# Moving the two FFN residual additions and the time-mix residual addition from the vector engine to GpSimd in the pipelined hybrid-layer kernel

A Trainium2 kernel in raw Bass, reviewed for correctness before it was run.

## The reference

~~~python
import numpy as np
import jax
import jax.numpy as jnp
def _softmax(x, axis=-1):
    return jax.nn.softmax(x, axis=axis)
def _gelu(x):
    return jax.nn.gelu(x, approximate=True)
def _silu(x):
    return jax.nn.silu(x)
def _sigmoid(x):
    return jax.nn.sigmoid(x)
def _layernorm(x, axis=-1, eps=1e-05):
    m = jnp.mean(x, axis=axis, keepdims=True)
    v = jnp.var(x, axis=axis, keepdims=True)
    return (x - m) / jnp.sqrt(v + eps)
def _scatter_add(tgt, idx, src, axis=0):
    return tgt.at[idx].add(src)
def _segment_sum(src, seg, n):
    return jax.ops.segment_sum(src, seg, n)
kernel_name = 'mk_hybrid_d1_jaxref_r8_a91dd8'
def setup_inputs(seed: int=0):
    np.random.seed(seed)
    _w = jnp.asarray
    def _L0_attn_a_setup():
        import jax, jax.numpy as jnp
        import numpy as np
        import math
        HIDDEN = 128
        NUM_LAYERS = 24
        INIT_RANGE = 0.02
        key = jax.random.key(seed)
        k1, k2 = jax.random.split(key)
        B, S, H = (4, 512, HIDDEN)
        hidden_states = jax.random.normal(k1, (B, S, H), dtype=jnp.float32)
        std = INIT_RANGE / math.sqrt(2.0 * NUM_LAYERS * H)
        W_q = jax.random.normal(k2, (H, H), dtype=jnp.float32) * std
        return {'hidden_states': hidden_states, 'W_q': W_q}
    _L0_attn_a_in = _L0_attn_a_setup()
    def _L0_attn_b_setup():
        import jax, jax.numpy as jnp
        import numpy as np
        B, T, C = (8, 256, 128)
        NL, LID = (12, 1)
        H = 4 * C
        def _ln(x, g, b):
            m = x.mean(-1, keepdims=True)
            v = ((x - m) ** 2).mean(-1, keepdims=True)
            return (x - m) * jax.lax.rsqrt(v + 1e-05) * g + b
        def _shift(x):
            return jnp.pad(x, ((0, 0), (1, 0), (0, 0)))[:, :-1]
        def _wkv(time_decay, time_first, k, v):
            w = -jnp.exp(time_decay)
            kt = jnp.moveaxis(k, 1, 0)
            vt = jnp.moveaxis(v, 1, 0)
            Bb, Cc = (k.shape[0], k.shape[2])
            init = (jnp.zeros((Bb, Cc), k.dtype), jnp.zeros((Bb, Cc), k.dtype), jnp.full((Bb, Cc), -1e+38, k.dtype))
            def step(carry, kv_t):
                aa, bb, pp = carry
                kk, vv = kv_t
                ww = time_first + kk
                p = jnp.maximum(pp, ww)
                e1 = jnp.exp(pp - p)
                e2 = jnp.exp(ww - p)
                out = (e1 * aa + e2 * vv) / (e1 * bb + e2)
                ww2 = pp + w
                p2 = jnp.maximum(ww2, kk)
                e1b = jnp.exp(ww2 - p2)
                e2b = jnp.exp(kk - p2)
                return ((e1b * aa + e2b * vv, e1b * bb + e2b, p2), out)
            _, out = jax.lax.scan(step, init, (kt, vt))
            return jnp.moveaxis(out, 0, 1)
        key = jax.random.key(seed)
        ks = jax.random.split(key, 8)
        f = lambda i, shape: 0.02 * jax.random.normal(ks[i], shape, jnp.float32)
        r01 = LID / (NL - 1)
        r10 = 1.0 - LID / NL
        h = np.arange(C, dtype=np.float64)
        decay = (-5 + 8 * (h / (C - 1)) ** (0.7 + 1.3 * r01)).astype(np.float32)
        zig = np.array([(i + 1) % 3 - 1 for i in range(C)]) * 0.5
        tfirst = (np.ones(C) * np.log(0.3) + zig).astype(np.float32)
        xpos = h / C
        tmk = (xpos ** r10).astype(np.float32)
        tmv = (xpos ** r10 + 0.3 * r01).astype(np.float32)
        tmr = (xpos ** (0.5 * r10)).astype(np.float32)
        cm = (xpos ** r10).astype(np.float32)
        return dict(x=jax.random.normal(ks[0], (B, T, C), jnp.float32), ln1_g=jnp.ones(C, jnp.float32), ln1_b=jnp.zeros(C, jnp.float32), ln2_g=jnp.ones(C, jnp.float32), ln2_b=jnp.zeros(C, jnp.float32), time_decay=jnp.asarray(decay), time_first=jnp.asarray(tfirst), time_mix_k=jnp.asarray(tmk), time_mix_v=jnp.asarray(tmv), time_mix_r=jnp.asarray(tmr), att_Wk=f(1, (C, C)), att_Wv=f(2, (C, C)), att_Wr=f(3, (C, C)), att_Wo=f(4, (C, C)), cm_k=jnp.asarray(cm), cm_r=jnp.asarray(cm), ffn_Wk=f(5, (H, C)), ffn_Wr=f(6, (C, C)), ffn_Wv=f(7, (C, H)))
    _L0_attn_b_in = _L0_attn_b_setup()
    def _L0_ffn_setup():
        import jax, jax.numpy as jnp
        import numpy as np
        B, S, D, F, E = (2, 256, 128, 512, 8)
        LN_EPS = 1e-05
        def _xavier(key, shape, fan_in, fan_out):
            a = np.sqrt(6.0 / (fan_in + fan_out))
            return jax.random.uniform(key, shape, jnp.float32, -a, a)
        key = jax.random.key(seed)
        ks = jax.random.split(key, 8)
        tgt = jax.random.normal(ks[0], (B, S, D), jnp.float32)
        router_w = _xavier(ks[1], (E, D), D, E)
        router_b = jnp.zeros((E,), jnp.float32)
        w1 = _xavier(ks[2], (E, D, F), D, F)
        b1 = jnp.zeros((E, F), jnp.float32)
        w2 = _xavier(ks[3], (E, F, D), F, D)
        b2 = jnp.zeros((E, D), jnp.float32)
        gamma = jnp.ones((D,), jnp.float32)
        beta = jnp.zeros((D,), jnp.float32)
        return {'tgt': tgt, 'router_w': router_w, 'router_b': router_b, 'w1': w1, 'b1': b1, 'w2': w2, 'b2': b2, 'gamma': gamma, 'beta': beta}
    _L0_ffn_in = _L0_ffn_setup()
    _d = {'L0_attn_a_hidden_states': _L0_attn_a_in['hidden_states'], 'L0_attn_a_W_q': _L0_attn_a_in['W_q'], 'L0_attn_b_ln1_g': _L0_attn_b_in['ln1_g'], 'L0_attn_b_ln1_b': _L0_attn_b_in['ln1_b'], 'L0_attn_b_ln2_g': _L0_attn_b_in['ln2_g'], 'L0_attn_b_ln2_b': _L0_attn_b_in['ln2_b'], 'L0_attn_b_time_decay': _L0_attn_b_in['time_decay'], 'L0_attn_b_time_first': _L0_attn_b_in['time_first'], 'L0_attn_b_time_mix_k': _L0_attn_b_in['time_mix_k'], 'L0_attn_b_time_mix_v': _L0_attn_b_in['time_mix_v'], 'L0_attn_b_time_mix_r': _L0_attn_b_in['time_mix_r'], 'L0_attn_b_att_Wk': _L0_attn_b_in['att_Wk'], 'L0_attn_b_att_Wv': _L0_attn_b_in['att_Wv'], 'L0_attn_b_att_Wr': _L0_attn_b_in['att_Wr'], 'L0_attn_b_att_Wo': _L0_attn_b_in['att_Wo'], 'L0_attn_b_cm_k': _L0_attn_b_in['cm_k'], 'L0_attn_b_cm_r': _L0_attn_b_in['cm_r'], 'L0_attn_b_ffn_Wk': _L0_attn_b_in['ffn_Wk'], 'L0_attn_b_ffn_Wr': _L0_attn_b_in['ffn_Wr'], 'L0_attn_b_ffn_Wv': _L0_attn_b_in['ffn_Wv'], 'L0_ffn_router_w': _L0_ffn_in['router_w'], 'L0_ffn_router_b': _L0_ffn_in['router_b'], 'L0_ffn_w1': _L0_ffn_in['w1'], 'L0_ffn_b1': _L0_ffn_in['b1'], 'L0_ffn_w2': _L0_ffn_in['w2'], 'L0_ffn_b2': _L0_ffn_in['b2'], 'L0_ffn_gamma': _L0_ffn_in['gamma'], 'L0_ffn_beta': _L0_ffn_in['beta']}
    _x0 = _d['L0_attn_a_hidden_states']
    _d['L0_attn_a_hidden_states'] = jax.random.normal(jax.random.fold_in(jax.random.key(seed), 1), (8, 512, 128), dtype=_x0.dtype)
    del _x0
    return _d
def reference(L0_attn_a_hidden_states, L0_attn_a_W_q, L0_attn_b_ln1_g, L0_attn_b_ln1_b, L0_attn_b_ln2_g, L0_attn_b_ln2_b, L0_attn_b_time_decay, L0_attn_b_time_first, L0_attn_b_time_mix_k, L0_attn_b_time_mix_v, L0_attn_b_time_mix_r, L0_attn_b_att_Wk, L0_attn_b_att_Wv, L0_attn_b_att_Wr, L0_attn_b_att_Wo, L0_attn_b_cm_k, L0_attn_b_cm_r, L0_attn_b_ffn_Wk, L0_attn_b_ffn_Wr, L0_attn_b_ffn_Wv, L0_ffn_router_w, L0_ffn_router_b, L0_ffn_w1, L0_ffn_b1, L0_ffn_w2, L0_ffn_b2, L0_ffn_gamma, L0_ffn_beta):
    def _L0_attn_a_ref(hidden_states, W_q):
        import jax, jax.numpy as jnp
        import numpy as np
        import math
        HIDDEN = 128
        NUM_LAYERS = 24
        INIT_RANGE = 0.02
        q = jnp.einsum('bsh,oh->bso', hidden_states, W_q)
        pre_attn = jnp.einsum('bso,bto->bst', q, hidden_states)
        attention = jnp.einsum('bst,bth->bsh', pre_attn, hidden_states)
        return attention
    def _L0_attn_b_ref(x, ln1_g, ln1_b, ln2_g, ln2_b, time_decay, time_first, time_mix_k, time_mix_v, time_mix_r, att_Wk, att_Wv, att_Wr, att_Wo, cm_k, cm_r, ffn_Wk, ffn_Wr, ffn_Wv):
        import jax, jax.numpy as jnp
        import numpy as np
        B, T, C = (8, 256, 128)
        NL, LID = (12, 1)
        H = 4 * C
        def _ln(x, g, b):
            m = x.mean(-1, keepdims=True)
            v = ((x - m) ** 2).mean(-1, keepdims=True)
            return (x - m) * jax.lax.rsqrt(v + 1e-05) * g + b
        def _shift(x):
            return jnp.pad(x, ((0, 0), (1, 0), (0, 0)))[:, :-1]
        def _wkv(time_decay, time_first, k, v):
            w = -jnp.exp(time_decay)
            kt = jnp.moveaxis(k, 1, 0)
            vt = jnp.moveaxis(v, 1, 0)
            Bb, Cc = (k.shape[0], k.shape[2])
            init = (jnp.zeros((Bb, Cc), k.dtype), jnp.zeros((Bb, Cc), k.dtype), jnp.full((Bb, Cc), -1e+38, k.dtype))
            def step(carry, kv_t):
                aa, bb, pp = carry
                kk, vv = kv_t
                ww = time_first + kk
                p = jnp.maximum(pp, ww)
                e1 = jnp.exp(pp - p)
                e2 = jnp.exp(ww - p)
                out = (e1 * aa + e2 * vv) / (e1 * bb + e2)
                ww2 = pp + w
                p2 = jnp.maximum(ww2, kk)
                e1b = jnp.exp(ww2 - p2)
                e2b = jnp.exp(kk - p2)
                return ((e1b * aa + e2b * vv, e1b * bb + e2b, p2), out)
            _, out = jax.lax.scan(step, init, (kt, vt))
            return jnp.moveaxis(out, 0, 1)
        xa = _ln(x, ln1_g, ln1_b)
        xx = _shift(xa)
        xk = xa * time_mix_k + xx * (1 - time_mix_k)
        xv = xa * time_mix_v + xx * (1 - time_mix_v)
        xr = xa * time_mix_r + xx * (1 - time_mix_r)
        k = jnp.einsum('btc,oc->bto', xk, att_Wk)
        v = jnp.einsum('btc,oc->bto', xv, att_Wv)
        r = jnp.einsum('btc,oc->bto', xr, att_Wr)
        rwkv = jax.nn.sigmoid(r) * _wkv(time_decay, time_first, k, v)
        x = x + jnp.einsum('bto,co->btc', rwkv, att_Wo)
        xc = _ln(x, ln2_g, ln2_b)
        xx2 = _shift(xc)
        xk2 = xc * cm_k + xx2 * (1 - cm_k)
        xr2 = xc * cm_r + xx2 * (1 - cm_r)
        kk = jnp.square(jax.nn.relu(jnp.einsum('btc,hc->bth', xk2, ffn_Wk)))
        kv = jnp.einsum('bth,ch->btc', kk, ffn_Wv)
        rkv = jax.nn.sigmoid(jnp.einsum('btc,oc->bto', xr2, ffn_Wr)) * kv
        return x + rkv
    def _L0_ffn_ref(tgt, router_w, router_b, w1, b1, w2, b2, gamma, beta):
        import jax, jax.numpy as jnp
        import numpy as np
        B, S, D, F, E = (2, 256, 128, 512, 8)
        LN_EPS = 1e-05
        def _xavier(key, shape, fan_in, fan_out):
            a = np.sqrt(6.0 / (fan_in + fan_out))
            return jax.random.uniform(key, shape, jnp.float32, -a, a)
        logits = jnp.einsum('bsd,ed->bse', tgt, router_w) + router_b
        rw = jax.nn.softmax(logits, axis=-1)
        rw = jnp.zeros_like(rw).at[..., 0].set(1.0)
        h = jax.nn.relu(jnp.einsum('bsd,edf->besf', tgt, w1) + b1[None, :, None, :])
        eo = jnp.einsum('besf,efd->besd', h, w2) + b2[None, :, None, :]
        tgt2 = jnp.einsum('besd,bse->bsd', eo, rw)
        x = tgt + tgt2
        mean = jnp.mean(x, axis=-1, keepdims=True)
        var = jnp.mean(jnp.square(x - mean), axis=-1, keepdims=True)
        return (x - mean) * jax.lax.rsqrt(var + LN_EPS) * gamma + beta
    x = L0_attn_a_hidden_states
    x = x + _L0_attn_a_ref(_layernorm(x, axis=-1), L0_attn_a_W_q)
    x = x + _L0_ffn_ref(_layernorm(x, axis=-1), L0_ffn_router_w, L0_ffn_router_b, L0_ffn_w1, L0_ffn_b1, L0_ffn_w2, L0_ffn_b2, L0_ffn_gamma, L0_ffn_beta)
    x = x + _L0_attn_b_ref(_layernorm(x, axis=-1), L0_attn_b_ln1_g, L0_attn_b_ln1_b, L0_attn_b_ln2_g, L0_attn_b_ln2_b, L0_attn_b_time_decay, L0_attn_b_time_first, L0_attn_b_time_mix_k, L0_attn_b_time_mix_v, L0_attn_b_time_mix_r, L0_attn_b_att_Wk, L0_attn_b_att_Wv, L0_attn_b_att_Wr, L0_attn_b_att_Wo, L0_attn_b_cm_k, L0_attn_b_cm_r, L0_attn_b_ffn_Wk, L0_attn_b_ffn_Wr, L0_attn_b_ffn_Wv)
    x = x + _L0_ffn_ref(_layernorm(x, axis=-1), L0_ffn_router_w, L0_ffn_router_b, L0_ffn_w1, L0_ffn_b1, L0_ffn_w2, L0_ffn_b2, L0_ffn_gamma, L0_ffn_beta)
    return x
_drawn_inputs = setup_inputs
def setup_inputs(seed=0):
    import zlib
    import numpy as np
    out = dict(_drawn_inputs(seed))
    spreads = {'L0_attn_b_ln1_g': (1.0, 0.6),
     'L0_attn_b_ln1_b': (0.0, 0.8),
     'L0_attn_b_ln2_g': (1.0, 0.6),
     'L0_attn_b_ln2_b': (0.0, 0.8),
     'L0_ffn_router_b': (0.0, 0.1),
     'L0_ffn_b1': (0.0, 0.1),
     'L0_ffn_b2': (0.0, 0.1),
     'L0_ffn_gamma': (1.0, 0.2),
     'L0_ffn_beta': (0.0, 0.1)}
    factors = {'L0_attn_b_time_decay': 8.0,
     'L0_attn_b_time_first': 8.0,
     'L0_attn_b_time_mix_k': 8.0,
     'L0_attn_b_time_mix_v': 8.0,
     'L0_attn_b_time_mix_r': 8.0,
     'L0_attn_b_att_Wk': 8.0,
     'L0_attn_b_att_Wv': 8.0,
     'L0_attn_b_att_Wr': 8.0,
     'L0_attn_b_att_Wo': 8.0,
     'L0_attn_b_cm_k': 8.0,
     'L0_attn_b_cm_r': 8.0,
     'L0_attn_b_ffn_Wk': 8.0,
     'L0_attn_b_ffn_Wr': 8.0,
     'L0_attn_b_ffn_Wv': 8.0}
    for name, (base, spread) in spreads.items():
        noise = np.random.default_rng([zlib.crc32(name.encode()), seed]).standard_normal(out[name].shape)
        drawn = base * np.exp(spread * noise) if base else spread * noise
        out[name] = jnp.asarray(drawn.astype(out[name].dtype))
    for name, factor in factors.items():
        out[name] = (out[name] * factor).astype(out[name].dtype)
    return out
~~~

## The kernel before

This version passed the check below.

Parts that the change does not touch are left out, as marked.

~~~python
from contextlib import ExitStack
import concourse.bass as bass
from concourse import mybir
from concourse.alu_op_type import AluOpType as ALU
F32 = mybir.dt.float32
ACT = mybir.ActivationFunctionType
P = 128
EPS = 1e-5
MIN_LOG = -1e38
STAGES = 4
QUIET_UNTIL = 2
WARM_UP = 16
DMA = 16
VECTORS = ["ln1_g", "ln1_b", "ln2_g", "ln2_b", "decay", "first", "mix_k", "mix_v", "mix_r", "cm_k", "cm_r", "b2"]
class At:
    def __init__(self, values, offset, active=True, quiet=False):
        self.values, self.offset, self.active, self.quiet = values, offset, active, quiet
        self.done, self.before = values[1][offset + 1], values[1][offset]
        self.looped = not isinstance(self.before, int)
        self.later = self.looped or self.before > 0
        self.first = not self.later
    def count(self, more=0, each=1):
# ... lines 23 to 30 left out
def hybrid_layer(nc, hidden, w_q, w1, w2, b1, wk, wv, wr, wo, f_wk, f_wr, f_wv, vectors, gamma, beta, out):
    B, T, C = hidden.shape
    J = T // P
    H = w1.shape[1] // P
    assert C == P and f_wk.shape[1] == H * P
    with ExitStack() as ctx:
        def sb(name, shape):
            return ctx.enter_context(nc.sbuf_tensor(name, shape, F32))
        def sem(name):
            return ctx.enter_context(nc.semaphore(name))
# ... lines 41 to 51 left out
        VEC = sb("VEC", [P, len(VECTORS)])
        GAMMA = sb("GAMMA", [P, C])
        BETA = sb("BETA", [P, J, C])
        IDENT = sb("IDENT", [P, P])
        ONE = sb("ONE", [P, 1])
        WDEC = sb("WDEC", [P, 1])
        WEXP = sb("WEXP", [P, 1])
        WROW = sb("WROW", [P, T])
        K_EPS, K_NEG, K_RSQRT = (sb(n, [P, 2 * J]) for n in ("K_EPS", "K_NEG", "K_RSQRT"))
# ... lines 61 to 63 left out
        banks = [ctx.enter_context(nc.psum_tensor(f"bank{n}", [P, T], F32)) for n in range(8)]
# ... lines 65 to 69 left out
        f2_banks = {"T": banks[0], "h": [banks[4], banks[2], banks[1], banks[0]], "z": banks[4]}
        loaded = {n: sem("loaded_" + n) for n in ("first", "ffn", "tmix", "cmix")}
        const_ready = sem("const_ready")
        ident_ready = sem("ident_ready")
# ... lines 74 to 95 left out
        class Ffn:
            def __init__(self, n, x, x_ready, y_out, out_used, banks):
                self.bank_T, self.bank_h, self.bank_z = banks["T"], banks["h"], banks["z"]
                self.z_rows = self.bank_z[:].rearrange("p (j c) -> p j c", j=J)
                self.x, self.x_ready = x, x_ready
                self.norm, self.znorm = Norm(n + "_y"), Norm(n + "_z", "scale only")
                self.xb, self.xb_ready = rows(n + "_xb"), sem(n + "_xb_ready")
                self.y, self.y_ready = rows(n + "_y"), sem(n + "_y_ready")
                self.yT_psum, self.yT_ready = sem(n + "_yT_psum"), sem(n + "_yT_ready")
# ... lines 105 to 110 left out
                self.zg, self.zg_ready = rows(n + "_zg"), sem(n + "_zg_ready")
                self.out, self.out_ready = y_out, sem(n + "_out_ready")
                self.out_used = out_used
        X0, x0_loaded = rows("X0"), sem("x0_loaded")
# ... lines 115 to 117 left out
        XNT = cols("XNT")
# ... lines 119 to 122 left out
        X2, X3, X4 = rows("X2"), rows("X3"), rows("X4")
        x2_kept = sem("x2_kept")
        stored = sem("stored")
        nt = Norm("tmix", "twice")
        X2K = rows("X2K")
        back_half, back_ready = sem("back_half"), sem("back_ready")
        N, n_ready = rows("N"), sem("n_ready")
# ... lines 130 to 154 left out
        o_psum = sem("o_psum")
        U1, u1_ready = rows("U1"), sem("u1_ready")
        X2U, x2u_ready = rows("X2U"), sem("x2u_ready")
        ncm = Norm("cmix")
        NC, nc_ready = rows("NC"), sem("nc_ready")
# ... lines 160 to 173 left out
        KVS, kvs_ready = cols("KVS"), sem("kvs_ready")
        x3_ready = sem("x3_ready")
        f1 = Ffn("f1", X1, x1_ready, X2, [(x2_kept, DMA), (n_ready, 1)], f1_banks)
        f2 = Ffn("f2", X3, x3_ready, X4, [(stored, DMA)], f2_banks)
        x2_ready, x4_ready = f1.out_ready, f2.out_ready
        def each_iteration(engines, body, after_first=None, dma_counts=()):
            first, last = STAGES, B
            stages = lambda values, i: [
                At(values, -s, i is None or 0 <= i - s < B, i is not None and not QUIET_UNTIL <= i < B + STAGES - 1 - QUIET_UNTIL)
                for s in range(STAGES)]
            span = range(-STAGES, 2)
            def numbers(i):
                return {each: {k: max(0, min(i + k, B)) * each for k in span} for each in (1, DMA)}
            for i in range(first):
                body(*stages(numbers(i), i))
                if i == 0 and after_first is not None:
                    after_first()
            with engines.Fori(first, last) as i:
                def held(value, name):
                    register = engines.alloc_register(name)
                    engines.reg_mov(register, value)
                    return engines.snap(register)
                registers = {1: {k: held(i + k, f"n{k + STAGES}") for k in range(-STAGES + 1, 2)}}
                registers[DMA] = {k: held((i + k) * DMA, f"dma{k + STAGES}") for k in dma_counts}
                body(*stages(registers, None))
            for i in range(last, B + STAGES - 1):
# ... lines 200 to 202 left out
        def _(sp):
# ... lines 204 to 206 left out
            def load_x0(b):
                if b.later:
                    sp.wait_ge(x1_ready, b.before)
                sp.dma_start(X0[:], of(x0_dram, b)).then_inc(x0_loaded, DMA)
            @step
            def keep_x2(b):
                sp.wait_ge(x2_ready, b.done)
                if b.later:
                    sp.wait_ge(x2u_ready, b.before)
                sp.dma_start(X2K[:], X2[:]).then_inc(x2_kept, DMA)
            @step
            def store(b):
                sp.wait_ge(x4_ready, b.done)
                sp.dma_start(of(out_dram, b), X4[:]).then_inc(stored, DMA)
            def of(dram, b):
                return dram[bass.ds(b.count() * T, T), :].rearrange("(j p) c -> p j c", p=P)
            def iteration(s0, s1, s2, s3):
                load_x0(s0)
                keep_x2(s2)
                store(s3)
            def weights():
                sp.dma_start(Wq[:], w_q).then_inc(loaded["first"], 16)
                sp.dma_start(VEC[:], vectors).then_inc(loaded["first"], 16)
                sp.dma_start(W1[:], w1).then_inc(loaded["ffn"], 16)
                sp.dma_start(B1[:], b1).then_inc(loaded["ffn"], 16)
                sp.dma_start(W2[:], w2.rearrange("(f p) c -> p f c", p=P)).then_inc(loaded["ffn"], 16)
                sp.dma_start(GAMMA[:], gamma).then_inc(loaded["ffn"], 16)
                sp.dma_start(BETA[:].rearrange("p j c -> p (j c)"), beta).then_inc(loaded["ffn"], 16)
                for t, d in ((Wk, wk), (Wv, wv), (Wr, wr), (Wo, wo)):
                    sp.dma_start(t[:], d).then_inc(loaded["tmix"], 16)
                sp.dma_start(FWk[:], f_wk).then_inc(loaded["cmix"], 16)
                sp.dma_start(FWr[:], f_wr).then_inc(loaded["cmix"], 16)
                sp.dma_start(FWv[:], f_wv.rearrange("(f p) c -> p f c", p=P)).then_inc(loaded["cmix"], 16)
            each_iteration(sp, iteration, after_first=weights)
            sp.wait_ge(stored, DMA * B)
        @block.gpsimd
        def _(pool):
            pool.memset(K_EPS[:], EPS).then_inc(const_ready, 1)
            pool.memset(K_NEG[:], -1.0).then_inc(const_ready, 1)
            pool.memset(K_RSQRT[:], -0.5).then_inc(const_ready, 1)
            pool.memset(ONE[:], 1.0).then_inc(const_ready, 1)
            pool.memset(IDENT[:], 0.0).then_inc(const_ready, 1)
            pool.wait_ge(const_ready, 5)
            pool.affine_select(out=IDENT[:], in_=IDENT[:], compare_op=ALU.not_equal, fill=1.0, base=0,
                               pattern=[[-1, P]], channel_multiplier=1).then_inc(ident_ready, 1)
            pool.memset(XA[:, 0:1], 0.0).then_inc(pads_ready, 1)
            pool.memset(XC[:, 0:1], 0.0).then_inc(pads_ready, 1)
            pool.memset(AB[:, :, 0:1], 0.0).then_inc(pads_ready, 1)
            pool.memset(PP[:, 0:1], MIN_LOG).then_inc(pads_ready, 1)
            @step
            def scale(b, n, users, with_bias=True):
                pool.wait_ge(n.mv_ready, b.done)
                for s in users:
                    if b.later:
                        pool.wait_ge(s, b.before)
                pool.tensor_tensor(n.ve[:, 0:J], n.mv[:, :, 1], K_EPS[:, 0:J], ALU.add).then_inc(n.ve_ready, 1)
                if with_bias:
                    pool.tensor_tensor(n.nm[:], n.mv[:, :, 0], K_NEG[:, 0:J], ALU.mult)
                pool.wait_ge(n.ve_ready, b.done)
                pool.tensor_tensor(n.rs[:, 0:J], n.ve[:, 0:J], K_RSQRT[:, 0:J], ALU.pow).then_inc(n.rs_ready, 1)
                if with_bias:
                    pool.wait_ge(n.rs_ready, b.done)
                    pool.tensor_tensor(n.nb[:], n.nm[:], n.rs[:, 0:J], ALU.mult).then_inc(n.nb_ready, 1)
            @step
            def scale_twice(b, n):
                pool.wait_ge(n.mv_ready, b.done)
                if b.later:
                    pool.wait_ge(back_ready, b.before)
                if b.later:
                    pool.wait_ge(n_ready, b.before)
                pool.tensor_tensor(n.ve[:, J:], n.mv[:, :, 1], K_EPS[:, 0:J], ALU.add).then_inc(n.ve_ready, 1)
                pool.tensor_tensor(n.nm[:], n.mv[:, :, 0], K_NEG[:, 0:J], ALU.mult)
                pool.wait_ge(n.ve_ready, b.done)
                pool.tensor_tensor(n.tmp[:], n.ve[:, J:], K_EPS[:, 0:J], ALU.mult).then_inc(n.tmp_ready, 1)
                pool.wait_ge(n.tmp_ready, b.done)
                pool.tensor_tensor(n.ve[:, 0:J], n.mv[:, :, 1], n.tmp[:], ALU.add).then_inc(n.q_ready, 1)
                pool.wait_ge(n.q_ready, b.done)
                pool.tensor_tensor(n.rs[:], n.ve[:], K_RSQRT[:], ALU.pow).then_inc(n.rs_ready, 1)
                pool.wait_ge(n.rs_ready, b.done)
                pool.tensor_tensor(n.nb[:], n.nm[:], n.rs[:, 0:J], ALU.mult).then_inc(n.nb_ready, 1)
            @step
            def back_scale(b, n):
                pool.wait_ge(n.rs_ready, b.done)
                if b.later:
                    pool.wait_ge(u1_ready, b.before)
                pool.tensor_tensor(n.tmp[:], n.ve[:, 0:J], n.rs[:, 0:J], ALU.mult).then_inc(back_half, 1)
                pool.wait_ge(back_half, b.done)
                pool.tensor_tensor(n.back[:], n.tmp[:], n.rs[:, J:], ALU.mult).then_inc(back_ready, 1)
            def iteration(s0, s1, s2, s3):
                scale(s0, na, [xn_ready])
                scale(s1, f1.znorm, [f1.out_ready], with_bias=False)
                scale(s2, ncm, [nc_ready])
                scale_twice(s1, nt)
                scale(s3, f2.znorm, [f2.out_ready], with_bias=False)
                back_scale(s1, nt)
                scale(s0, f1.norm, [f1.y_ready])
                scale(s2, f2.norm, [f2.y_ready])
            each_iteration(pool, iteration)
        @block.vector
        def _(dve):
            v = nc.vector
            @step
            def stats(b, n, src, src_ready, each=1):
                dve.wait_ge(src_ready, b.count(1, each))
                if b.later:
                    dve.wait_ge(n.mv_ready, b.before)
                for j in range(J):
                    last = v.bn_stats(n.stats[:, j, :], src[:, j, :])
                last.then_inc(n.stats_done, 1)
            @step
            def mean_var(b, n, scale_ready):
                if b.later:
                    dve.wait_ge(scale_ready, b.before)
                dve.wait_ge(n.stats_done, b.done)
                v.memset(n.carry[:], 0.0)
                for j in range(J):
                    last = v.bn_aggr(n.mv[:, j, :], n.stats[:, j, :])
                last.then_inc(n.mv_ready, 1)
            @step
            def attn_out(b):
                dve.wait_ge(attn_psum, b.done)
                if b.later:
                    dve.wait_ge(f1.y_ready, b.before)
                if b.later:
                    dve.wait_ge(f1.xb_ready, b.before)
                v.tensor_tensor(X1[:], bank_aA[:].rearrange("p (j c) -> p j c", j=J), X0[:], ALU.add).then_inc(x1_ready, 1)
            @step
            def ffn_residual(b, f):
                if b.first:
                    dve.wait_ge(loaded["ffn"], 5 * DMA)
                dve.wait_ge(f.x_ready, b.done)
                if b.later:
                    dve.wait_ge(f.out_ready, b.before)
                v.tensor_tensor(f.xb[:], f.x[:], BETA[:], ALU.add).then_inc(f.xb_ready, 1)
            @step
            def ffn_gain(b, f):
                if b.first:
                    dve.wait_ge(loaded["ffn"], 5 * DMA)
                dve.wait_ge(f.znorm.mv_ready, b.done)
                if b.later:
                    dve.wait_ge(f.out_ready, b.before)
                for j in range(J):
                    last = v.scalar_tensor_tensor(f.zg[:, j, :], f.z_rows[:, j, :], f.znorm.mv[:, j, 0:1], GAMMA[:],
                                                  ALU.subtract, ALU.mult)
                last.then_inc(f.zg_ready, 1)
            @step
            def ffn_out(b, f):
                dve.wait_ge(f.znorm.rs_ready, b.done)
                dve.wait_ge(f.zg_ready, b.done)
                dve.wait_ge(f.xb_ready, b.done)
                for s, each in f.out_used:
                    if b.later:
                        dve.wait_ge(s, b.count(0, each))
                for j in range(J):
                    last = v.scalar_tensor_tensor(f.out[:, j, :], f.zg[:, j, :], f.znorm.rs[:, j:j + 1], f.xb[:, j, :],
                                                  ALU.mult, ALU.add)
                last.then_inc(f.out_ready, 1)
            @step
            def change(b, x, x_ready, diff, diff_ready, diff_used):
                dve.wait_ge(x_ready, b.done)
                for s in diff_used:
                    if b.later:
                        dve.wait_ge(s, b.before)
                v.tensor_tensor(diff[:], x[:, 1:], x[:, 0:T], ALU.subtract).then_inc(diff_ready, 1)
            @step
            def mix(b, x, diff, diff_ready, weight, dst, dst_ready, dst_used):
                dve.wait_ge(diff_ready, b.done)
                if b.later:
                    dve.wait_ge(dst_used, b.before)
                v.scalar_tensor_tensor(dst[:], diff[:], vec(weight), x[:, 0:T], ALU.mult, ALU.add).then_inc(dst_ready, 1)
            @step
            def running_max(b):
                dve.wait_ge(k_psum, b.done)
                if b.later:
                    dve.wait_ge(diff_ready, b.before)
                v.tensor_tensor_scan(PP[:, 1:], WROW[:], bank_k[:], MIN_LOG, ALU.add, ALU.max).then_inc(pp_ready, 1)
            @step
            def differences(b):
                dve.wait_ge(pp_ready, b.done)
                if b.later:
                    dve.wait_ge(low_ready, b.before)
                if b.later:
                    dve.wait_ge(high_ready, b.before)
                v.scalar_tensor_tensor(DIFF[:, 0, :], PP[:, 0:T], WDEC[:], bank_k[:], ALU.add, ALU.subtract)
                v.scalar_tensor_tensor(DIFF[:, 1, :], bank_k[:], vec("first"), PP[:, 0:T],
                                       ALU.add, ALU.subtract).then_inc(diff_ready, 1)
            @step
            def exponents_low(b):
                dve.wait_ge(diff_ready, b.done)
                if b.later:
                    dve.wait_ge(ea_ready, b.before)
                v.tensor_scalar(LOW[:], DIFF[:], 0.0, None, ALU.min).then_inc(low_ready, 1)
            @step
            def exponents_high(b):
                dve.wait_ge(diff_ready, b.done)
                if b.later:
                    dve.wait_ge(eb_ready, b.before)
                v.tensor_scalar(HIGH[:], DIFF[:], 0.0, None, ALU.max).then_inc(high_ready, 1)
            @step
# ... lines 406 to 416 left out
                    dve.wait_ge(nd_ready, b.before)
                v.tensor_tensor(EA[:, 1, :], EA[:, 2, :], bank_v[:], ALU.mult).then_inc(m2_ready, 1)
            @step
            def denominator_sum(b):
                dve.wait_ge(ea_ready, b.done)
                dve.wait_ge(eb_ready, b.done)
                if b.later:
                    dve.wait_ge(m1_ready, b.before)
                v.tensor_tensor_scan(AB[:, 1, 1:], EA[:, 0, :], EB[:, 0, :], 0.0, ALU.mult, ALU.add).then_inc(b_ready, 1)
            @step
            def numerator_sum(b):
                dve.wait_ge(ev_ready, b.done)
                dve.wait_ge(ea_ready, b.done)
                if b.later:
                    dve.wait_ge(m1_ready, b.before)
                v.tensor_tensor_scan(AB[:, 0, 1:], EA[:, 0, :], EV[:], 0.0, ALU.mult, ALU.add).then_inc(ab_ready, 1)
            @step
            def weighted(b):
                dve.wait_ge(b_ready, b.done)
                dve.wait_ge(ab_ready, b.done)
                if b.later:
                    dve.wait_ge(nd_ready, b.before)
                v.tensor_tensor(M1[:], AB[:, :, 0:T], EB[:, 1:2, :].broadcast_to([P, 2, T]), ALU.mult).then_inc(m1_ready, 1)
            @step
            def with_current(b):
                dve.wait_ge(m1_ready, b.done)
                dve.wait_ge(m2_ready, b.done)
                if b.later:
                    dve.wait_ge(rw_ready, b.before)
                if b.later:
                    dve.wait_ge(dn_ready, b.before)
                v.tensor_tensor(ND[:], M1[:], EA[:, 1:3, :], ALU.add).then_inc(nd_ready, 1)
            @step
            def gate_sum(b):
                dve.wait_ge(nd_ready, b.done)
                dve.wait_ge(er_ready, b.done)
                if b.later:
                    dve.wait_ge(ld_ready, b.before)
                v.scalar_tensor_tensor(DN[:], ER[:], 1.0, ND[:, 1, :], ALU.add, ALU.mult).then_inc(dn_ready, 1)
            @step
            def gate_log(b):
                dve.wait_ge(ld_ready, b.done)
                if b.later:
                    dve.wait_ge(rc_ready, b.before)
                v.scalar_tensor_tensor(RL[:], bank_r[:], 0.0, LD[:], ALU.min, ALU.subtract).then_inc(rl_ready, 1)
            @step
            def gated(b):
                dve.wait_ge(rc_ready, b.done)
                if b.later:
                    dve.wait_ge(o_psum, b.before)
                v.tensor_tensor(RW[:], ND[:, 0, :], RC[:], ALU.mult).then_inc(rw_ready, 1)
            @step
            def tmix_out(b):
                dve.wait_ge(o_psum, b.done)
                dve.wait_ge(back_ready, b.done)
                if b.later:
                    dve.wait_ge(nc_ready, b.before)
                if b.later:
                    dve.wait_ge(x2u_ready, b.before)
                o = bank_o[:].rearrange("p (j c) -> p j c", j=J)
                for j in range(J):
                    last = v.scalar_tensor_tensor(U1[:, j, :], N[:, j, :], nt.back[:, j:j + 1], o[:, j, :],
                                                  ALU.mult, ALU.add)
                last.then_inc(u1_ready, 1)
            @step
            def tmix_residual(b):
                dve.wait_ge(u1_ready, b.done)
                dve.wait_ge(x2_kept, b.count(1, DMA))
                if b.later:
                    dve.wait_ge(x3_ready, b.before)
                v.tensor_tensor(X2U[:], X2K[:], U1[:], ALU.add).then_inc(x2u_ready, 1)
            @step
            def cgate_log(b):
                dve.wait_ge(ld2_ready, b.done)
                if b.later:
                    dve.wait_ge(sg_ready, b.before)
                v.scalar_tensor_tensor(RL2[:], bank_r2[:], 0.0, LD2[:], ALU.min, ALU.subtract).then_inc(rl2_ready, 1)
            @step
            def cmix_gated(b):
                dve.wait_ge(sg_ready, b.done)
                dve.wait_ge(kv_psum, b.done)
                if b.later:
                    dve.wait_ge(x3_ready, b.before)
                v.tensor_tensor(KVS[:], bank_kv[:], SG[:], ALU.mult).then_inc(kvs_ready, 1)
            @step
            def cmix_out(b):
                dve.wait_ge(kvs_ready, b.done)
                dve.wait_ge(x2u_ready, b.done)
                if b.later:
                    dve.wait_ge(f2.y_ready, b.before)
                if b.later:
                    dve.wait_ge(f2.xb_ready, b.before)
                v.tensor_tensor(X3[:], KVS[:].rearrange("p (j c) -> p j c", j=J), X2U[:], ALU.add).then_inc(x3_ready, 1)
            def iteration(s0, s1, s2, s3):
                with_current(s2)
                gate_sum(s2)
                stats(s0, na, X0, x0_loaded, each=DMA)
                gate_log(s2)
                mean_var(s0, na, na.nb_ready)
                stats(s1, f1.znorm, f1.z_rows, f1.z_psum)
                gated(s2)
                mean_var(s1, f1.znorm, f1.znorm.rs_ready)
                ffn_gain(s1, f1)
                tmix_out(s2)
                stats(s2, ncm, U1, u1_ready)
                mean_var(s2, ncm, ncm.nb_ready)
                ffn_out(s1, f1)
                ffn_residual(s3, f2)
                stats(s1, nt, X2, x2_ready)
                mean_var(s1, nt, back_ready)
                attn_out(s0)
                tmix_residual(s2)
                stats(s0, f1.norm, X1, f1.x_ready)
                change(s2, XC, xc_ready, DC, dc_ready, [xk2_ready, xr2_ready])
                mix(s2, XC, DC, dc_ready, "cm_r", XR2, xr2_ready, r2_psum)
                mean_var(s0, f1.norm, f1.norm.nb_ready)
                mix(s2, XC, DC, dc_ready, "cm_k", XK2, xk2_ready, kk_psum[H - 1])
                stats(s3, f2.znorm, f2.z_rows, f2.z_psum)
                ffn_residual(s0, f1)
                mean_var(s3, f2.znorm, f2.znorm.rs_ready)
                change(s1, XA, xa_ready, DX, dx_ready, [xk_ready, xv_ready, xr_ready])
                ffn_gain(s3, f2)
                mix(s1, XA, DX, dx_ready, "mix_k", XK, xk_ready, k_psum)
                mix(s1, XA, DX, dx_ready, "mix_v", XV, xv_ready, v_psum)
                mix(s1, XA, DX, dx_ready, "mix_r", XR, xr_ready, r_psum)
                running_max(s1)
                cgate_log(s2)
                differences(s1)
                ffn_out(s3, f2)
                exponents_low(s1)
                cmix_gated(s2)
                exponents_high(s1)
                cmix_out(s2)
                stats(s2, f2.norm, X3, f2.x_ready)
                denominator_sum(s1)
                new_values(s1)
                mean_var(s2, f2.norm, f2.norm.nb_ready)
                numerator_sum(s1)
                first_values(s1)
                weighted(s1)
            def decay_along_tokens():
                dve.wait_ge(pads_ready, 4)
                dve.wait_ge(loaded["first"], 2 * DMA)
                dve.wait_ge(decay_ready, 1)
                v.memset(WROW[:], 0.0).then_inc(decay_row, 1)
                dve.wait_ge(decay_row, 1)
                v.tensor_scalar(WROW[:], WROW[:], WDEC[:], None, ALU.add).then_inc(decay_row, 1)
                dve.wait_ge(decay_row, 2)
            each_iteration(dve, iteration, after_first=decay_along_tokens, dma_counts=(1, -1, -3))
        @block.scalar
        def _(act):
            a = nc.scalar
            @step
            def normed(b, n, src, dst, dst_ready, dst_used):
                act.wait_ge(n.nb_ready, b.done)
                for s in dst_used:
                    if b.later:
                        act.wait_ge(s, b.before)
                for j in range(J):
                    last = a.activation(dst[:, j, :], src[:, j, :], ACT.Identity, scale=n.rs[:, j:j + 1], bias=n.nb[:, j:j + 1])
                last.then_inc(dst_ready, 1)
            @step
            def evacuate(b, src, src_ready, dst, dst_ready, dst_used):
                act.wait_ge(src_ready, b.done)
                for s in dst_used:
                    if b.later:
                        act.wait_ge(s, b.before)
                a.activation(dst, src, ACT.Copy).then_inc(dst_ready, 1)
            @step
            def evacuate_affine(b, src_ready, bank, dst, gain, shift, dst_ready, dst_used):
                act.wait_ge(src_ready, b.done)
                for s in dst_used:
                    if b.later:
                        act.wait_ge(s, b.before)
                a.activation(dst[:, 1:], bank[:], ACT.Identity, scale=vec(gain), bias=vec(shift)).then_inc(dst_ready, 1)
            @step
            def ffn_y_bias(b, f):
                act.wait_ge(f.yT_psum, b.done)
                if b.later:
                    act.wait_ge(f.z_psum, b.before)
                a.activation(f.yTb[:], f.bank_T[:], ACT.Identity, bias=vec("b2")).then_inc(f.yTb_ready, 1)
            @step
            def ffn_relu(b, f, n):
                if b.first:
                    act.wait_ge(loaded["ffn"], 5 * DMA)
                act.wait_ge(f.h_psum[n], b.done)
                if b.later:
# ... lines 604 to 630 left out
            def cmix_square(b, n):
# ... lines 632 to 634 left out
                a.activation(KK[:, n, :], KR[:, n, :], ACT.Square).then_inc(kk_ready[n], 1)
            def iteration(s0, s1, s2, s3):
                cmix_square(s3, 2)
                cmix_square(s3, 3)
# ... lines 639 to 661 left out
                evacuate(s0, bank_aP[:, 0:C], proj_psum, PROJ[:], proj_ready, [attn_psum])
                normed(s2, ncm, U1, NC, nc_ready, [ncT_psum])
                ffn_relu(s3, f2, 3)
                evacuate_affine(s2, ncT_psum, bank_cT, XC, "ln2_g", "ln2_b", xc_ready, [xk2_ready, xr2_ready])
                normed(s1, nt, X2, N, n_ready, [nT_psum, u1_ready])
                one(s2, AR2, bank_r2, ACT.Abs, r2_psum, ar2_ready, er2_ready)
                evacuate_affine(s1, nT_psum, bank_tT, XA, "ln1_g", "ln1_b", xa_ready, [xk_ready, xv_ready, xr_ready])
# ... lines 669 to 676 left out
            a.preload_act_table_set("natural_log_exp_and_others")
            act.wait_ge(loaded["first"], 2 * DMA)
            a.activation(WEXP[:], vec("decay"), ACT.Exp).then_inc(decay_exp, 1)
            act.wait_ge(decay_exp, 1)
            a.mul(WDEC[:], WEXP[:], -1.0).then_inc(decay_ready, 1)
            act.wait_ge(const_ready, 5)
            act.wait_ge(pads_ready, 4)
            each_iteration(act, iteration)
        @block.tensor
        def _(pe):
# ... lines 687 to 712 left out
            def attn_proj(b, users):
                if b.first:
                    pe.wait_ge(loaded["first"], 2 * DMA)
                pe.wait_ge(gram_ready, b.done)
                for s, count in b.freed(users):
# ... lines 718 to 736 left out
            def ffn_hidden(b, f, n, users):
                if b.first:
                    pe.wait_ge(loaded["ffn"], 5 * DMA)
                pe.wait_ge(f.yT_ready, b.done)
                for s, count in b.freed(users):
# ... lines 742 to 752 left out
            def ffn_down(b, f, n):
                if b.first:
                    pe.wait_ge(loaded["ffn"], 5 * DMA)
                pe.wait_ge(f.h_ready[n], b.done)
                for j in range(J):
# ... lines 758 to 768 left out
            @step
            def tmix_product(b, x, x_ready, w, bank, done, users):
                if b.first:
                    pe.wait_ge(loaded["tmix"], 4 * DMA)
                pe.wait_ge(x_ready, b.done)
                for s, count in b.freed(users):
                    pe.wait_ge(s, count)
                t_.matmul(bank[:], w[:], x[:], start=True, stop=True).then_inc(done, 1)
            @step
            def tmix_o(b, users):
                if b.first:
                    pe.wait_ge(loaded["tmix"], 4 * DMA)
                pe.wait_ge(rw_ready, b.done)
                for s, count in b.freed(users):
# ... lines 783 to 794 left out
            def cmix_up(b, n, users):
                if b.first:
                    pe.wait_ge(loaded["cmix"], 3 * DMA)
                pe.wait_ge(xk2_ready, b.done)
                for s, count in b.freed(users):
# ... lines 800 to 802 left out
            def cmix_down(b, n, users=()):
                if b.first:
                    pe.wait_ge(loaded["cmix"], 3 * DMA)
                pe.wait_ge(kk_ready[n], b.done)
                for s, count in b.freed(users):
# ... lines 808 to 814 left out
            def cmix_r(b, users):
                if b.first:
                    pe.wait_ge(loaded["cmix"], 3 * DMA)
                pe.wait_ge(xr2_ready, b.done)
                for s, count in b.freed(users):
# ... lines 820 to 822 left out
                last.then_inc(r2_psum, 1)
            def iteration(s0, s1, s2, s3):
                cmix_down(s3, 1)
                cmix_down(s3, 2)
# ... lines 827 to 849 left out
                ffn_hidden(s3, f2, 2, [(rl2_ready, s2.before), (f2.h_ready[2], s3.before)])
                tmix_o(s2, [(kr_ready[3], s2.before), (xc_ready, s2.before), (u1_ready, s2.before)])
                ffn_hidden(s3, f2, 3,
                           [(f2.yTb_ready, s3.done), (f1.h_ready[1], s1.done), (diff_ready, s1.before), (kr_ready[1], s2.before), (f2.h_ready[3], s3.before)])
# ... lines 854 to 864 left out
                ffn_down(s3, f2, 0)
                cmix_transpose(s2, [(u1_ready, s2.done), (kr_ready[3], s2.before), (xc_ready, s2.before)])
                ffn_down(s3, f2, 1)
                ffn_down(s3, f2, 2)
# ... lines 869 to 876 left out
                cmix_up(s2, 2, [(f1.zg_ready, s1.done), (f1.yTb_ready, s1.done), (kr_ready[2], s2.before)])
                cmix_up(s2, 3, [(xc_ready, s2.done), (u1_ready, s2.done), (kr_ready[3], s2.before)])
                tmix_product(s1, XK, xk_ready, Wk, bank_k, k_psum,
                             [(kr_ready[1], s2.done), (f2.h_ready[3], s3.done), (f2.yTb_ready, s3.done), (f1.h_ready[1], s1.done), (diff_ready, s1.before)])
                cmix_down(s2, 0, [(gram_ready, s0.done), (kvs_ready, s2.before)])
            pe.wait_ge(ident_ready, 1)
            each_iteration(pe, iteration)
def kernel(**inputs):
    import numpy as np
# ... lines 886 to 888 left out
    rw = {n[len("L0_attn_b_"):]: a for n, a in get.items() if n.startswith("L0_attn_b_")}
    ffn = {n[len("L0_ffn_"):]: a for n, a in get.items() if n.startswith("L0_ffn_")}
    hidden = get["L0_attn_a_hidden_states"]
    C = hidden.shape[2]
    J = hidden.shape[1] // P
    vectors = {"ln1_g": rw["ln1_g"], "ln1_b": rw["ln1_b"], "ln2_g": rw["ln2_g"], "ln2_b": rw["ln2_b"],
               "decay": rw["time_decay"], "first": rw["time_first"], "mix_k": rw["time_mix_k"],
               "mix_v": rw["time_mix_v"], "mix_r": rw["time_mix_r"], "cm_k": rw["cm_k"], "cm_r": rw["cm_r"],
               "b2": ffn["b2"][0]}
    laid = {
        "hidden": hidden, "w_q": get["L0_attn_a_W_q"],
        "w1": ffn["w1"][0], "w2": ffn["w2"][0], "b1": ffn["b1"][0].reshape(-1, P).T,
        "wk": rw["att_Wk"].T, "wv": rw["att_Wv"].T, "wr": rw["att_Wr"].T, "wo": rw["att_Wo"].T,
        "f_wk": rw["ffn_Wk"].T, "f_wr": rw["ffn_Wr"].T, "f_wv": rw["ffn_Wv"].T,
        "vectors": np.stack([vectors[n] for n in VECTORS], axis=1),
        "gamma": np.tile(ffn["gamma"], (P, 1)), "beta": np.tile(ffn["beta"], (P, J)),
# ... lines 905 to 907 left out
    for name, a in laid.items():
        a = np.ascontiguousarray(a)
        arrays["in_" + name] = a
        args.append(nc.dram_tensor("in_" + name, a.shape, mybir.dt.from_np(a.dtype), kind="ExternalInput").ap())
    args.append(nc.dram_tensor("out_x", hidden.shape, F32, kind="ExternalOutput").ap())
# ... lines 913 to 915 left out
~~~

## The change

The vector engine carries most of the elementwise work, so three plain SBUF additions go to GpSimd, which has spare time. `ffn_residual` for both FFNs now opens each GpSimd iteration. For f1 this means stage 1 of the next iteration in place of the end of stage 0. `tmix_residual` follows the `ncm` scale step. The semaphores keep their meaning, and GpSimd gains one DMA-count register for the `x2_kept` wait.

~~~diff
--- before.py
+++ after.py
@@ -291,18 +291,36 @@
                     pool.wait_ge(u1_ready, b.before)
                 pool.tensor_tensor(n.tmp[:], n.ve[:, 0:J], n.rs[:, 0:J], ALU.mult).then_inc(back_half, 1)
                 pool.wait_ge(back_half, b.done)
                 pool.tensor_tensor(n.back[:], n.tmp[:], n.rs[:, J:], ALU.mult).then_inc(back_ready, 1)
+            @step
+            def ffn_residual(b, f):
+                if b.first:
+                    pool.wait_ge(loaded["ffn"], 5 * DMA)
+                pool.wait_ge(f.x_ready, b.done)
+                if b.later:
+                    pool.wait_ge(f.out_ready, b.before)
+                pool.tensor_tensor(f.xb[:], f.x[:], BETA[:], ALU.add).then_inc(f.xb_ready, 1)
+            @step
+            def tmix_residual(b):
+                pool.wait_ge(u1_ready, b.done)
+                pool.wait_ge(x2_kept, b.count(1, DMA))
+                if b.later:
+                    pool.wait_ge(x3_ready, b.before)
+                pool.tensor_tensor(X2U[:], X2K[:], U1[:], ALU.add).then_inc(x2u_ready, 1)
             def iteration(s0, s1, s2, s3):
+                ffn_residual(s1, f1)
+                ffn_residual(s3, f2)
                 scale(s0, na, [xn_ready])
                 scale(s1, f1.znorm, [f1.out_ready], with_bias=False)
                 scale(s2, ncm, [nc_ready])
+                tmix_residual(s2)
                 scale_twice(s1, nt)
                 scale(s3, f2.znorm, [f2.out_ready], with_bias=False)
                 back_scale(s1, nt)
                 scale(s0, f1.norm, [f1.y_ready])
                 scale(s2, f2.norm, [f2.y_ready])
-            each_iteration(pool, iteration)
+            each_iteration(pool, iteration, dma_counts=(-1,))
         @block.vector
         def _(dve):
             v = nc.vector
             @step
@@ -329,16 +347,8 @@
                     dve.wait_ge(f1.y_ready, b.before)
                 if b.later:
                     dve.wait_ge(f1.xb_ready, b.before)
                 v.tensor_tensor(X1[:], bank_aA[:].rearrange("p (j c) -> p j c", j=J), X0[:], ALU.add).then_inc(x1_ready, 1)
-            @step
-            def ffn_residual(b, f):
-                if b.first:
-                    dve.wait_ge(loaded["ffn"], 5 * DMA)
-                dve.wait_ge(f.x_ready, b.done)
-                if b.later:
-                    dve.wait_ge(f.out_ready, b.before)
-                v.tensor_tensor(f.xb[:], f.x[:], BETA[:], ALU.add).then_inc(f.xb_ready, 1)
             @step
             def ffn_gain(b, f):
                 if b.first:
                     dve.wait_ge(loaded["ffn"], 5 * DMA)
@@ -477,15 +487,8 @@
                 for j in range(J):
                     last = v.scalar_tensor_tensor(U1[:, j, :], N[:, j, :], nt.back[:, j:j + 1], o[:, j, :],
                                                   ALU.mult, ALU.add)
                 last.then_inc(u1_ready, 1)
-            @step
-            def tmix_residual(b):
-                dve.wait_ge(u1_ready, b.done)
-                dve.wait_ge(x2_kept, b.count(1, DMA))
-                if b.later:
-                    dve.wait_ge(x3_ready, b.before)
-                v.tensor_tensor(X2U[:], X2K[:], U1[:], ALU.add).then_inc(x2u_ready, 1)
             @step
             def cgate_log(b):
                 dve.wait_ge(ld2_ready, b.done)
                 if b.later:
@@ -520,20 +523,17 @@
                 tmix_out(s2)
                 stats(s2, ncm, U1, u1_ready)
                 mean_var(s2, ncm, ncm.nb_ready)
                 ffn_out(s1, f1)
-                ffn_residual(s3, f2)
                 stats(s1, nt, X2, x2_ready)
                 mean_var(s1, nt, back_ready)
                 attn_out(s0)
-                tmix_residual(s2)
                 stats(s0, f1.norm, X1, f1.x_ready)
                 change(s2, XC, xc_ready, DC, dc_ready, [xk2_ready, xr2_ready])
                 mix(s2, XC, DC, dc_ready, "cm_r", XR2, xr2_ready, r2_psum)
                 mean_var(s0, f1.norm, f1.norm.nb_ready)
                 mix(s2, XC, DC, dc_ready, "cm_k", XK2, xk2_ready, kk_psum[H - 1])
                 stats(s3, f2.znorm, f2.z_rows, f2.z_psum)
-                ffn_residual(s0, f1)
                 mean_var(s3, f2.znorm, f2.znorm.rs_ready)
                 change(s1, XA, xa_ready, DX, dx_ready, [xk_ready, xv_ready, xr_ready])
                 ffn_gain(s3, f2)
                 mix(s1, XA, DX, dx_ready, "mix_k", XK, xk_ready, k_psum)
~~~

## The check

The check is the build for the chip, then a run in the instruction-level simulator with its race detector on. The run must end, and the outputs must be finite and agree with the reference within bounds. The ways it can end:

A. it passes
B. a data race: two accesses to the same memory (SBUF, PSUM or DRAM) that nothing orders, a PSUM bank conflict among them
C. a semaphore race: a wait that different increments can meet, or an increment or clear that is not ordered with a wait and can change what the wait sees
D. deadlock or hang: instructions wait on each other for ever, whether the build finds the cycle, the simulator stops, or the run times out
E. NaN or inf turns up in an output or on the way
F. wrong values: finite, but they differ from the reference by more than the check allows
G. a read of memory that was never written or still holds another tile's data, or an access out of bounds
H. the build refuses the kernel: no space, an operand or instruction that the hardware rules do not allow, or a check of the builder such as low-precision accumulation
I. the chip stops the program with an error

## The review, before the run

The main risk is GpSimd's in-order stream. A wait placed at its head could block a `scale` step on which the awaited value depends.

**`ffn_residual(s1, f1)`, first in the iteration.** In iteration i it handles b=i-1.
- It waits `x1_ready >= i`, produced by `attn_out(s0)` in DVE iteration i-1. GpSimd's own iteration i-1 ran `scale(s0, f1.norm, ...)`, which waits for statistics of that same X1, so the value is already there.
- `f.out_ready >= i-1` comes from `ffn_out(s1, f1)` in DVE iteration i-1, which precedes `attn_out` in program order.
- The consumer, `ffn_out(s1, f1)` in iteration i, waits `xb_ready >= i`, which this step supplies.
- `attn_out(s0)` in iteration i overwrites X1 only after `f1.xb_ready >= i`. The shift from s0 to s1 therefore stays covered by `dve.wait_ge(f1.xb_ready, b.before)`.

**`ffn_residual(s3, f2)`.** It waits for X3 of b=i-3, written by `cmix_out(s2)` in DVE iteration i-1.
- This is the most delicate place. The tail of that chain uses `cmix_down(s3, 1)` and `cmix_square(s3, 2)` from the next PE and ACT iterations.
- GpSimd already ended iteration i-1 with `scale(s2, f2.norm, ...)`, which needs statistics of the same X3. The new wait is already met and adds no edge to a cycle.
- `f2.out_ready` comes from `ffn_out(s3, f2)`, earlier in DVE order than those statistics.

**`tmix_residual(s2)`.** It follows `scale(s2, ncm, ...)`, which already implies `u1_ready`.
- `x2_kept` comes from SP's `keep_x2(s2)`. That needs X2 from iteration i-1 and the previous `x2u_ready`, and nothing later on GpSimd.
- SP's preceding `load_x0` and `store` depend only on DVE iteration i-1.
- `x3_ready >= b.before` was met one iteration earlier.
- `scale_twice` behind it needs `ffn_out(s1)`, whose `xb_ready` and `rs_ready` were both issued earlier. No cycle found.

**Buffers.**
- `f.xb`: written by GpSimd and read by `ffn_out`. Reuse waits on `f.out_ready`.
- X1 and X3: the GpSimd reads follow `f.x_ready`. Overwrites wait on `xb_ready` and `y_ready`.
- X2U: `cmix_out` waits `x2u_ready, b.done`. The rewrite waits `x3_ready, b.before`.
- U1: `tmix_out` waits `x2u_ready, b.before`.
- X2K: the next DMA waits on `x2u_ready`, so two `x2_kept` transfers never overlap and no partial count can satisfy the wait.
- BETA: the first use waits `loaded["ffn"], 5 * DMA`, and five loads increment that semaphore. DVE keeps its own GAMMA wait in `ffn_gain`.

**Waits DVE lost.** Other steps still make them: `stats` on X1, X3 and U1, `ffn_gain` on `out_ready`, `cmix_gated` on `x3_ready`, and `ffn_out(s1)` on the same `x2_kept` count. No visible PSUM release uses `xb_ready` or `x2u_ready`.

**Counts.** `xb_ready` and `x2u_ready` still rise by one per batch, from one engine.
- In the loop, `b.count(1, DMA)` at offset -2 needs key -1, and `dma_counts=(-1,)` supplies it.
- DVE still needs 1, -1 and -3: -1 serves `ffn_out(s1)`.
- At i=8 the static count is 7*16=112, right for b=6. Inactive stages at both ends match the producers.

**Legality and numerics.** All operands are same-shape fp32 SBUF tensors starting at partition 0. The Trainium skill's "GPSIMD Engine Reference" bars GpSimd from PSUM, and none is touched. That page also warns that consecutive Pool instructions do not order the cores. No moved result is read back by GpSimd, so this does not bite. The shared port costs time only. The fp32 additions are unchanged.

The least trusted place is the head-of-iteration wait on X3, closed by the preceding `f2.norm` scale. A small doubt remains over PE waits in lines not shown.

A 94%, B 2%, C 0.5%, D 2%, E 0.25%, F 0.5%, G 0.25%, H 0.5%, I 0%.

Forecast: A

## The result

The version passed the check. It also gave the right result on a Trainium2 chip.

## Which parts matter

Each of these was run through the same check:

- the change without its part at lines 482 to 488 (from `def tmix_residual(b):`) of the kernel before: passed the check

## Why

The moved code keeps semaphore waits that were already written out in full, so the change of engine takes away program order on DVE but no ordering that the accesses shown need. What could still break is a cycle through GpSimd's in-order stream. For each new wait, nothing that the producer is seen to need stands later in GpSimd's stream.

**Head of the iteration, f1.** In iteration i, `ffn_residual(s1, f1)` handles b=i-1 and waits for `x1_ready` to reach i.
- The producer is `attn_out(s0)` in DVE iteration i-1.
- Near the end of iteration i-1 GpSimd has already run `scale(s0, f1.norm, [f1.y_ready])`. That waits for statistics taken by `stats(s0, f1.norm, X1, f1.x_ready)`, so the new wait is already met.

The slip here would have been to keep the old stage and write `s0` at the head.
- GpSimd would then wait for `attn_out(s0)` of the same iteration.
- On DVE that step stands behind `ffn_out(s1, f1)`, which waits for `dve.wait_ge(f.znorm.rs_ready, b.done)`.
- The increment comes from `scale(s1, f1.znorm, ...)`, queued behind the blocked head. That is a deadlock by iteration 1 at the latest (not run).

**Head of the iteration, f2.** `ffn_residual(s3, f2)` waits for X3 of b=i-3, which `cmix_out(s2)` writes in iteration i-1. `scale(s2, f2.norm, ...)` of GpSimd iteration i-1 already needed statistics of that X3.

**The time-mix residual.** `tmix_residual(s2)` stands behind `scale(s2, ncm, [nc_ready])`, whose statistics wait for `u1_ready`. `keep_x2(s2)` on SP needs X2 from `ffn_out(s1, f1)` one iteration earlier and the previous `x2u_ready`. Neither needs anything later on GpSimd.

**Overwrites.**
- X1: `attn_out` in iteration i waits `dve.wait_ge(f1.xb_ready, b.before)`, a value of i. The moved step supplies exactly i for b=i-1. `ffn_out(s1, f1)`, earlier on DVE, already waits for the same value.
- X3: `cmix_out(s2)` waits for `f2.xb_ready` at i-2, which the head step supplies.
- U1 and X2U: `tmix_out` waits for `x2u_ready`, and the residual waits for `x3_ready`.
- These waits would have been easy to omit while reader and writer shared DVE. After the move, the order between a GpSimd access and a DVE access has to come from a semaphore. Here other waits imply each of these as well: `ffn_out` waits for `xb_ready` before the overwrites of X1 and X3, `cmix_out` of the iteration before waits for the same `x2u_ready`, and the last `f2.norm` scale implies `x3_ready`.

**Counts.** f1's residual is active for i=1 to 8 and f2's for i=3 to 10, eight increments each. `pool.wait_ge(x2_kept, b.count(1, DMA))` at offset -2 uses key -1, and `dma_counts=(-1,)` adds that register. Without it the table for `DMA` inside `Fori` would be empty and the build would most likely fail. The body of `count` is left out above, and this was not run. DVE still needs -1 for `ffn_out(s1, f1)`.

**Legality.** The additions use fp32 SBUF tensors only and touch no PSUM.

The run that keeps the old DVE definition of `tmix_residual` settles little. Its call is gone, so an uncalled function stays behind. No run tests the position of each step or the omission of a wait. The argument about cycles also passes over PE and ACT lines that are left out, and there it rests on the pass.

## On a chip

This version also gave the right result on a Trainium2 chip, so correctness is not left to the simulator alone. What stays open is speed: by the Trainium skill's "GPSIMD Engine Reference", a two-input elementwise operation takes about twice as long on GpSimd as on VectorE and shares its SBUF interfaces. No timing is shown here.

## The review in hindsight

The forecast of A was right. The deciding step was to compare the new waits for X1 and X3 at the head of the iteration with waits that GpSimd had already passed in its previous iteration: "The new wait is already met and adds no edge to a cycle." That closed the deadlock question for these two waits without the PE and ACT lines that are left out; the `x2_kept` wait was argued separately through SP.

The other needed step was the shift of f1 from s0 to s1. The review tied it to `dve.wait_ge(f1.xb_ready, b.before)` and so covered the overwrite of X1. Its count of 112 for `x2_kept` at i=8 also holds: b=6 needs seven transfers of 16. No real flaw was found.

## What to carry to other kernels

When a step moves to another in-order engine, write down for each of its waits which iteration produces the value, and check that nothing behind the step in the new stream feeds that producer. A wait already implied by an earlier wait on the same engine adds no cycle. Then check every overwrite of the step's inputs and outputs for a semaphore wait, explicit or implied by another wait, because the order between the two engines has to come from a semaphore. Where wait values come from a table of registers for each engine, check that the new engine has the entries the step uses.
